# A change to a kernel

A Trainium2 kernel in raw Bass. Each change is traced through the code before it is run; then its result is given, and at the end why.

## The inputs

From the reference program:

~~~python
kernel_name = 'mk_adaln_d1_jaxref_r8_78a280'
~~~

The reference program's inputs, by name, type and shape:

~~~text
L0_attn_x: float32 [16, 256, 128]
L0_attn_time_decay: float32 [1, 1, 128]
L0_attn_time_first: float32 [1, 1, 128]
L0_attn_time_mix_k: float32 [1, 1, 128]
L0_attn_time_mix_v: float32 [1, 1, 128]
L0_attn_time_mix_r: float32 [1, 1, 128]
L0_attn_Wk: float32 [128, 128]
L0_attn_Wv: float32 [128, 128]
L0_attn_Wr: float32 [128, 128]
L0_attn_Wo: float32 [128, 128]
L0_ffn_gate_w: float32 [8, 128]
L0_ffn_w1: float32 [8, 512, 128]
L0_ffn_w2: float32 [8, 128, 512]
L0_ffn_w3: float32 [8, 512, 128]
L0_c: float32 [16, 128]
L0_wmod: float32 [128, 768]
~~~

## The kernel

This version passes the check below. Parts that the changes do not touch are left out, as marked.

~~~python
from contextlib import ExitStack
import concourse.bass as bass
from concourse import mybir
F32 = mybir.dt.float32
F32R = mybir.dt.float32r
BF16 = mybir.dt.bfloat16
I32 = mybir.dt.int32
U32 = mybir.dt.uint32
ALU = mybir.AluOpType
ACT = mybir.ActivationFunctionType
AX_X = mybir.AxisListType.X
P = 128
B, T, C = 16, 256, 128
TOKENS = B * T
E, F = 8, 512
FB = F // P
CHUNK = 512
SEQS = CHUNK // T
TILES = CHUNK // P
NCH = TOKENS // CHUNK
PAIRT = 2 * TILES
REGION = TOKENS + P
DUMMY = E * REGION
# ... lines 24 to 31 stand in the diff
NOWHERE = 1 << 20
EPS = 1e-5
JITTER2 = 0.02
assert (2 * TOKENS + E * (P - 1)) // P <= NT and NT % RING == 0
def bc(ap, axis, n):
    u = ap.unsqueeze(axis)
    shape = list(u.shape)
    shape[axis] = n
    return u.to_broadcast(shape)
def block_program(nc, x_d, par_d, wproj_d, gatew_d, w1_d, w3_d, w2_d, cT_d, wmod_d, out_d):
    with ExitStack() as ctx:
        def sb(name, shape, dt=F32):
            return ctx.enter_context(nc.sbuf_tensor(name, shape, dt))
        sems = {}
        def S(name):
            if name not in sems:
                sems[name] = ctx.enter_context(nc.semaphore(name))
            return sems[name]
        rows_d = nc.dram_tensor("expert_rows", [DUMMY + P, ROW], F32, kind="Internal").ap()
        y_d = nc.dram_tensor("choice_rows", [2 * TOKENS, C], F32, kind="Internal").ap()
        gates_d = nc.dram_tensor("gate_scratch", [B, 2 * C], F32, kind="Internal").ap()
        bank = [ctx.enter_context(nc.psum_tensor(f"bank{i}", [P, 512], F32)) for i in range(8)]
        pK, pV, pR, pXn, pXn2, pBack, pAttn, pSmall = bank
        pGate, pUp, pHt, pXt, pY = bank[0:2], bank[2:4], bank[4:6], bank[6], bank[7]
        pLogit = pSmall[:, 0:TILES * E]
        pRank = pAttn[:, 0:PAIRT * E]
        pCount = pAttn[:, 128:128 + E]
        ident = sb("ident", [P, P])
        before = sb("before", [P, P], BF16)
# ... lines 61 to 64 left out
        wproj = sb("wproj", [P, 4, C])
        wnow = sb("wnow", [P, 3, C])
        wprev = sb("wprev", [P, 3, C])
# ... lines 68 to 75 left out
        wmod = sb("wmod", [P, 6 * C])
        mods = sb("mods", [P, 4, B])
        gsign = sb("gsign", [B, 2 * C])
        gabs = sb("gabs", [B, 2 * C])
        graw = sb("graw", [B, 2 * C])
        gone = sb("gone", [B, 2 * C])
        gfix = sb("gfix", [B, 2 * C])
        gates = sb("gates", [P, B, 2, C])
        wog = sb("wog", [P, B, C])
# ... lines 85 to 87 left out
        prio = sb("prio", [P, E])
# ... lines 89 to 94 left out
        arena = sb("arena", [P, 16 * CHUNK + 2])
# ... lines 96 to 108 left out
        xs = sb("xs", [P, TOKENS // P, C])
# ... lines 110 to 114 left out
        bn2 = sb("bn2", [P, TILES, 6])
        mv2 = sb("mv2", [P, TILES, 2])
        lnv2 = sb("lnv2", [P, TILES])
        rstd2 = sb("rstd2", [P, TILES])
        xn = sb("xn", [P, TILES, C])
        xn2 = sb("xn2", [P, TILES, C])
        hT = sb("hT", [P, 2, SEQS, T + 1])
        h2T = sb("h2T", [P, CHUNK])
        pmax = sb("pmax", [P, SEQS, T + 1])
        z = carve(CHUNK)
        fac = carve(2, 5, CHUNK)
        fv = carve(CHUNK)
        state = carve(2, CHUNK + 1)
        mean = carve(2, CHUNK)
        rabs = sb("rabs", [P, CHUNK])
        rexp = sb("rexp", [P, CHUNK])
        lden = sb("lden", [P, CHUNK])
        garg = sb("garg", [P, CHUNK])
        gfac = sb("gfac", [P, CHUNK])
        yT = sb("yT", [P, CHUNK])
        hrow = sb("hrow", [P, 2, 2, 2, TILES, ROW])
        LL = sb("LL", [P, 2, PAIRT, E])
        top = sb("top", [P, 2, PAIRT])
        eq = sb("eq", [P, 2, PAIRT, E])
        pick = sb("pick", [P, 2, PAIRT, E])
        pbest = sb("pbest", [P, 2, PAIRT])
        hot = sb("hot", [P, 2, PAIRT, E])
        hots = sb("hots", [P, PAIRT, E], BF16)
# ... lines 143 to 145 left out
        keep = sb("keep", [P, 2, PAIRT, E])
        dexp = sb("dexp", [P, 2, PAIRT, E])
        kexp = sb("kexp", [P, 2, PAIRT, E])
        ksum = sb("ksum", [P, 2, PAIRT])
        base = sb("base", [P, E])
        pos = sb("pos", [P, PAIRT, E])
# ... lines 152 to 169 left out
        X = [sb(f"X{i}", [P, ROW]) for i in range(RING)]
# ... lines 171 to 175 left out
        yy = [sb(f"yy{i}", [P, C]) for i in range(RING)]
        ych = [w[:].rearrange("p (k c) -> p k c", c=C) for w in (w1, w3)]
        seq2 = lambda ap: ap.rearrange("p (s t) -> p s t", s=SEQS)
        til = lambda ap: ap.rearrange("p (k c) -> p k c", k=TILES)
        def settle(eng):
            eng.sem_inc(S(f"settled_{eng.engine.name}"), 1)
        block = ctx.enter_context(nc.Block())
        def front(step):
# ... lines 184 to 186 left out
            with step.engine.Fori(0, (NCH - 4) // 2, 1) as i:
                step.loop = i
                step(i * 2 + 2)
                step(i * 2 + 3, odd=True)
            for c in range(NCH - 2, NCH + 1):
                step(c, odd=c == NCH - 1)
        def step_kind(c):
            flat = isinstance(c, int)
            return flat and c == 0, not flat or c < NCH - 1, not flat or c < NCH - 2, not flat or c < NCH
        SINGLE = NCH // 2 - 2
        ROUNDS = SINGLE + 4
# ... lines 198 to 202 left out
        def pair_of(r):
            return r if r < SINGLE else SINGLE + (r - SINGLE) // 2
        def par_of(c, odd):
            return c % 2 if isinstance(c, int) else int(odd)
        def round_of(c, loop, odd):
            if isinstance(c, int):
                return None if c < 3 else c - (NCH - 2) + SINGLE
            return loop if odd else None
        @block.sync
        def _(sp):
            xv = x_d.rearrange("b (h p) c -> p (b h) c", p=P)
            cut = 2 * TILES
            sp.dma_start(xs[:, 0:cut, :], xv[:, 0:cut, :]).then_inc(S("x_head"), 16)
# ... lines 216 to 219 left out
            sp.dma_start(xs[:, cut:, :], xv[:, cut:, :]).then_inc(S("x_rest"), 16)
# ... lines 221 to 232 left out
            for e in range(E):
                row = sp.value_load(ends_row[0:1, e:e + 1], min_val=e * REGION, max_val=e * REGION + TOKENS)
                sp.dma_start(rows_d[bass.ds(row, P), :], padrow[:]).then_inc(S("pads_landed"), 16)
            sp.wait_ge(S("dummy_stored"), 16)
            sp.wait_ge(S("pads_landed"), 16 * E)
            sp.wait_ge(S("rows_landed"), PAIR_DMAS * NCH // 2)
            sp.wait_ge(S("table_ready"), 1)
            def load_tile(j, b):
                row = sp.value_load(table[0:1, 0, bass.ds(j, 1)], min_val=0, max_val=DUMMY)
                sp.dma_start(X[b][:], rows_d[bass.ds(row, P), :]).then_inc(S(f"tile_loaded{b}"), 16)
# ... lines 243 to 251 left out
            for c in range(NCH):
                for g in range(2):
                    sp.dma_start(ych[g][:, c * TILES:(c + 1) * TILES, :],
                                 yv[:, g, c * TILES:(c + 1) * TILES, :]).then_inc(S(f"y_loaded{c}"), 16)
            ov = out_d.rearrange("b (h p) c -> p (b h) c", p=P)
            for c in range(NCH):
                sp.wait_ge(S("out_ready"), c + 1)
                sp.dma_start(ov[:, c * TILES:(c + 1) * TILES, :],
                             xs[:, c * TILES:(c + 1) * TILES, :]).then_inc(S("out_stored"), 16)
            sp.wait_ge(S("out_stored"), 16 * NCH)
        @block.gpsimd
        def _(pool):
            pool.memset(ident[:], 0.0).then_inc(S("blank"), 1)
# ... lines 265 to 267 left out
            pool.affine_select(out=ident[:], in_=ident[:], compare_op=ALU.not_equal, fill=1.0, base=0,
                               pattern=[[-1, P]], channel_multiplier=1).then_inc(S("ident_ready"), 1)
            pool.affine_select(out=before[:], in_=before[:], compare_op=ALU.is_gt, fill=0.0, base=0,
                               pattern=[[1, P]], channel_multiplier=-1).then_inc(S("before_ready"), 1)
            fl = dict(allow_small_or_imprecise_dtypes=True)
            pool.iota(prio[:], [[-1, E]], base=E, channel_multiplier=0, **fl).then_inc(S("tables"), 1)
            pool.iota(ereg[:], [[REGION, E]], base=0, channel_multiplier=0, **fl).then_inc(S("tables"), 1)
            pool.iota(eoff[:], [[F, E]], base=0, channel_multiplier=0, **fl).then_inc(S("tables"), 1)
            pool.iota(base[:], [[REGION, E]], base=0, channel_multiplier=0, **fl).then_inc(S("tables"), 1)
            pool.iota(thr[:], [[P, TOKENS // P]], base=0, channel_multiplier=0, **fl).then_inc(S("tables"), 1)
            pool.iota(pcol[:, 0:1], [[0, 1]], base=0, channel_multiplier=1, **fl).then_inc(S("tables"), 1)
            pool.iota(pcol[:, 1:2], [[0, 1]], base=0, channel_multiplier=P, **fl).then_inc(S("tables"), 1)
            pool.iota(ids[:], [[TOKENS, 2], [P, TOKENS // P]], base=0, channel_multiplier=1).then_inc(S("ids_ready"), 1)
            pool.memset(padrow[:], 0.0).then_inc(S("padrow_ready"), 1)
            pool.wait_ge(S("padrow_ready"), 1)
            pool.iota(padrow[:, C:C + 1].bitcast(I32), [[0, 1]], base=NOWHERE, channel_multiplier=0)\
                .then_inc(S("padrow_ready"), 1)
            pool.wait_ge(S("gates_loaded"), 16)
            pool.wait_ge(S("par_loaded"), 32)
            pool.tensor_tensor(wog[:], bc(wproj[:, 3, :], 1, B), gates[:, :, 0, :], ALU.mult)\
                .then_inc(S("wog_ready"), 1)
            pool.wait_ge(S("ids_ready"), 1)
            def address(q):
                for h in range(2):
                    m = pool.tensor_copy(hrow[:, q % 2, h, :, :, C].bitcast(I32),
                                         ids[:, :, q * PAIRT + h * TILES:q * PAIRT + (h + 1) * TILES])
                m.then_inc(S("dest_ready"), 1)
            address(0)
            address(1)
# ... lines 297 to 302 stand in the diff
                w = window(r)
                for t in range(w.start, w.stop):
                    for g in range(2):
                        pool.indirect_dma_start(
                            rows_d, bass.IndirectOffsetOnAxis(ap=places[:, g, t:t + 1].bitcast(U32), axis=0),
                            hrow[:, q % 2, t // TILES, g, t % TILES, :], None).then_inc(S("rows_landed"), 16)
                if r < SINGLE:
                    pool.wait_ge(S("rows_landed"), PAIR_DMAS * (q + 1))
                    address(q + 2)
            with pool.Fori(0, NT // RING, 1) as i:
                for b in range(RING):
                    pool.wait_ge(S("y_ready"), i * RING + (b + 1))
                    settle(pool)
                    pool.indirect_dma_start(
                        y_d, bass.IndirectOffsetOnAxis(ap=X[b][:, C:C + 1].bitcast(U32), axis=0), yy[b][:], None,
                        bounds_check=2 * TOKENS - 1, oob_is_err=False).then_inc(S(f"y_landed{b}"), 16)
        @block.tensor
        def _(pe):
            pe.wait_ge(S("cond_loaded"), 32)
            pe.wait_ge(S("csilu_ready"), 1)
            for n, j in enumerate((0, 1, 3, 4)):
                pe.matmul(pAttn[:, n * B:(n + 1) * B], wmod[:, j * C:(j + 1) * C], csilu[:], start=True, stop=True)
            for n, j in enumerate((2, 5)):
                m = pe.matmul(pBack[0:B, n * C:(n + 1) * C], csilu[:], wmod[:, j * C:(j + 1) * C],
# ... lines 327 to 329 left out
            def turn1(c, first=False):
# ... lines 331 to 333 left out
                for k in range(TILES):
                    m = pe.transpose(pXn[:, k * P:(k + 1) * P], xn[:, k, :], ident[:])
                m.then_inc(S("xnT_ready"), 1)
            def project(n, buf, dst, done):
                pe.matmul(seq2(dst[:]), wnow[:, n, :], hT[:, buf, :, 1:], start=True, stop=False)
                pe.matmul(seq2(dst[:]), wprev[:, n, :], hT[:, buf, :, 0:T], start=False, stop=True).then_inc(S(done), 1)
            def proj_k(c, buf, first=False):
# ... lines 341 to 343 left out
                project(0, buf, pK, "k_ready")
            def proj_v(c, buf, first=False):
                if not first:
                    pe.wait_ge(S("vprods_ready"), c)
                project(1, buf, pV, "v_ready")
            def proj_r(c, buf, first=False):
                if not first:
                    pe.wait_ge(S("garg_ready"), c)
                project(2, buf, pR, "r_ready")
            def ranks(r):
                pe.wait_ge(S("hots_ready"), r + 1)
                w = window(r)
                n = w.stop - w.start
                hv = hots[:, w, :].rearrange("p t e -> p (t e)")
                pe.matmul(pRank[:, 0:n * E], before[:], hv, start=True, stop=False)
                for d in range(1, n):
                    m = pe.matmul(pRank[:, d * E:n * E], ones[:], hv[:, 0:(n - d) * E], start=False, stop=d == n - 1)
# ... lines 361 to 363 left out
            def step(c, odd=False):
                is0, has1, has2, has = step_kind(c)
                nxt = 1 - par_of(c, odd)
                if has1:
                    proj_k(c + 1, nxt)
                if not is0:
                    pe.wait_ge(S("xn2_ready"), c)
                    for k in range(TILES):
                        m = pe.transpose(pXn2[:, k * P:(k + 1) * P], xn2[:, k, :], ident[:])
                    m.then_inc(S("xn2T_ready"), 1)
                r = round_of(c, step.loop, odd)
                if r is not None:
# ... lines 376 to 378 left out
                if not is0:
# ... lines 380 to 386 left out
                    for k in range(TILES):
                        m = pe.transpose(pBack[:, k * P:(k + 1) * P], h2T[:, k * P:(k + 1) * P], ident[:])
                    m.then_inc(S("back_ready"), 1)
                if has2:
                    turn1(c + 2)
                if has:
                    pe.wait_ge(S("yT_ready"), c + 1)
                    for k in range(TILES):
                        m = pe.matmul(pAttn[:, k * P:(k + 1) * P], yT[:, k * P:(k + 1) * P],
                                      wog[:, bass.ds(c * SEQS + k // (TILES // SEQS), 1), :],
# ... lines 397 to 412 left out
            ranks(ROUNDS - 1)
            pe.wait_ge(S("plan_ready"), 1)
            for n in range(2):
                m = pe.transpose(pSmall[0:1, 256 + n * NT:256 + (n + 1) * NT], plan[0:NT, n:n + 1], ident[0:NT, 0:NT])
# ... lines 417 to 420 left out
            def turn_x(j, b, u, first=False):
# ... lines 422 to 424 left out
                pe.transpose(pXt[:, 0:P], X[b][:, 0:C], ident[:]).then_inc(S("tile_turned"), 1)
            def weights_of(j):
                return pe.value_load(table[0:1, 1, bass.ds(j, 1)], min_val=0, max_val=(E - 1) * F)
            def gate_up(j, b, off, first=False):
# ... lines 429 to 432 left out
                for dst, high, low, done in ((pGate, w1h, w1, "gate_ready"), (pUp, w3h, w3, "up_ready")):
                    wh, wl = (t[:, bass.ds(off, F)].bitcast(F32R) for t in (high, low))
# ... lines 435 to 437 left out
            def turn_h(j, b, first=False):
# ... lines 439 to 441 left out
                for k in range(FB):
                    m = pe.transpose(pHt[b % 2][:, k * P:(k + 1) * P], hh[b % 2][:, k * P:(k + 1) * P], ident[:])
                m.then_inc(S("h_turned"), 1)
            def down(j, b, off, first=False):
# ... lines 446 to 448 left out
                for k in range(FB):
                    m = pe.matmul(pY[:, 0:C], hhT[b % 2][:, k * P:(k + 1) * P], w2[:, bass.ds(off + k * P, P)],
                                  start=k == 0, stop=k == FB - 1)
                m.then_inc(S("down_ready"), 1)
            def loads(j):
                return 16 * (j // RING + 1)
            def tile_step(s, b, offs, i=None):
                flat = isinstance(s, int)
                if not flat or s < NT:
                    gate_up(s, b, offs[0], first=flat and s < 2)
                if (not flat or s + 1 < NT) and b < RING - 1:
                    offs[1] = weights_of(s + 1)
                if not flat or s + 1 < NT:
                    turn_x(s + 1, (b + 1) % RING, loads(s + 1) if flat else i * 16 + 32 + 16 * ((b + 1) // RING))
                if not flat or 0 <= s - 1 < NT:
                    turn_h(s - 1, (b - 1) % RING, first=flat and s < 3)
                if not flat or s >= 2:
                    down(s - 2, (b - 2) % RING, offs[-2] if -2 in offs else weights_of(s - 2), first=flat and s < 3)
                return {k - 1: v for k, v in offs.items()}
            turn_x(0, 0, loads(0), first=True)
            offs = {0: weights_of(0)}
            for s in range(RING):
                offs = tile_step(s, s, offs)
            with pe.Fori(0, NT // RING - 2, 1) as i:
                offs = {0: weights_of(i * RING + RING)}
                for b in range(RING):
                    offs = tile_step(i * RING + (RING + b), b, offs, i)
# ... lines 476 to 487 stand in the diff
            act.wait_ge(S("cond_loaded"), 32)
            act.activation(cexp[:], cT[:], ACT.Exp, scale=-1.0).then_inc(S("cexp_ready"), 1)
            act.wait_ge(S("par_loaded"), 32)
            act.activation(edecay[:], par[:, 0:1], ACT.Exp).then_inc(S("edecay_ready"), 1)
            act.wait_ge(S("eps_ready"), 1)
            def inv_std(c, mv, lnv, rstd, moments, logged, ready):
                act.wait_ge(S(moments), c + 1)
                act.activation(lnv[:], mv[:, :, 1], ACT.Ln, bias=eps[:, 0:1]).then_inc(S(logged), 1)
                act.wait_ge(S(logged), c + 1)
                act.activation(rstd[:], lnv[:], ACT.Exp, scale=-0.5).then_inc(S(ready), 1)
            def std1(c):
                inv_std(c, mv1, lnv1, rstd1, "moments1_ready", "lnv1_ready", "rstd1_ready")
            def std2(c):
                inv_std(c, mv2, lnv2, rstd2, "moments2_ready", "lnv2_ready", "rstd2_ready")
            def norm(c, dst, rstd, shift, ready):
                for k in range(TILES):
                    m = act.activation(dst[:, k, :], xs[:, bass.ds(c * TILES + k, 1), :], ACT.Identity,
                                       scale=rstd[:, k:k + 1], bias=shift[:, k:k + 1])
                m.then_inc(S(ready), 1)
            def norm1(c):
                act.wait_ge(S("shift1_ready"), c + 1)
                norm(c, xn, rstd1, shift1, "xn_ready")
            def factors(c, buf, n):
                act.wait_ge(S("z_ready"), c + 1)
                plus, minus = ((edecay[:, 0:1], wdecay[:, 0:1]), (par[:, 1:2], first_neg[:, 0:1]))[n]
                pair = fac[:, buf, 2 * n:2 * n + 2, :]
# ... lines 514 to 517 left out
            def modulate1(c, buf, first=False):
# ... lines 519 to 521 left out
                for s in range(SEQS):
                    m = act.activation(hT[:, buf, s, 1:], pXn[:, s * T:(s + 1) * T], ACT.Identity,
                                       scale=mods[:, 1, bass.ds(c * SEQS + s, 1)],
                                       bias=mods[:, 0, bass.ds(c * SEQS + s, 1)])
                m.then_inc(S("hT_ready"), 1)
            def modulate2(c):
                act.wait_ge(S("xn2T_ready"), c + 1)
                for s in range(SEQS):
                    m = act.activation(h2T[:, s * T:(s + 1) * T], pXn2[:, s * T:(s + 1) * T], ACT.Identity,
                                       scale=mods[:, 3, bass.ds(c * SEQS + s, 1)],
                                       bias=mods[:, 2, bass.ds(c * SEQS + s, 1)])
                m.then_inc(S("h2T_ready"), 1)
            def step(c, odd=False):
                is0, has1, has2, has = step_kind(c)
                buf = par_of(c, odd)
                if has2:
                    std1(c + 2)
                if not is0:
                    std2(c - 1)
                if has:
                    factors(c, buf, 1)
                if has2:
                    norm1(c + 2)
                if has:
# ... lines 546 to 549 left out
                if not is0:
                    modulate2(c - 1)
                r = round_of(c, step.loop, odd)
                if r is not None:
                    likely(r)
                if has:
                    act.wait_ge(S("den_ready"), c + 1)
                    act.activation(lden[:], mean[:, 0, :], ACT.Ln).then_inc(S("lden_ready"), 1)
                    act.wait_ge(S("garg_ready"), c + 1)
                    act.activation(gfac[:], garg[:], ACT.Exp).then_inc(S("gfac_ready"), 1)
                if has1:
                    factors(c + 1, 1 - buf, 0)
                if has2:
                    modulate1(c + 2, buf)
                if not is0:
                    flat = isinstance(c, int)
                    pair = (c - 1) // 2 if flat else step.loop + int(odd)
                    half = (c - 1) % 2 if flat else int(not odd)
                    parity = pair % 2 if flat else step.loop * -1 + 1 if odd else step.loop
                    act.wait_ge(S("back_ready"), c)
                    act.wait_ge(S("dest_ready"), pair + 1)
                    act.activation(hrow[:, bass.ds(parity, 1), half, :, :, 0:C].squeeze(1),
                                   bc(til(pBack[:]), 1, 2), ACT.Copy).then_inc(S("rows_ready"), 1)
            def likely(r):
                act.wait_ge(S("dif_ready"), r + 1)
                w = window(r)
                act.activation(dexp[:, :, w, :], dif[:, :, w, :], ACT.Exp).then_inc(S("dexp_ready"), 1)
# ... lines 577 to 587 left out
            likely(ROUNDS - 1)
            act.wait_ge(S("x1_ready"), NCH)
# ... lines 590 to 598 left out
            def weigh(j, b):
                act.wait_ge(S("down_ready"), j + 1)
                act.activation(yy[b][:], pY[:, 0:C], ACT.Copy, scale=X[b][:, C + 1:C + 2]).then_inc(S("y_ready"), 1)
            def tile_step(s, b):
                flat = isinstance(s, int)
                if not flat or s < NT:
                    silu(s, b, first=flat and s < 2)
                if not flat or s >= 2:
                    weigh(s - 2, (b - 2) % RING)
            for s in range(RING):
                tile_step(s, s)
            with act.Fori(0, NT // RING - 2, 1) as i:
                for b in range(RING):
                    tile_step(i * RING + (RING + b), b)
            for s in range(NT - RING, NT + 2):
                tile_step(s, s % RING)
        @block.vector
        def _(dve):
            dve.memset(eps[:], EPS).then_inc(S("eps_ready"), 1)
            dve.memset(hT[:, :, :, 0], 0.0)
            dve.memset(pmax[:, :, 0], NEG)
            dve.memset(state[:, :, 0], 0.0)
            dve.memset(ones8[:], 1.0).then_inc(S("edges_ready"), 1)
            dve.wait_ge(S("cexp_ready"), 1)
            dve.tensor_scalar_add(cinv[:], cexp[:], 1.0).then_inc(S("cond"), 1)
            dve.wait_ge(S("cond"), 1)
# ... lines 625 to 634 stand in the diff
                    m = dve.bn_aggr(mv[:, k, :], bn[:, k, :])
# ... lines 636 to 643 stand in the diff
                    .then_inc(S(ready), 1)
            def shift1_(c, first=False):
# ... lines 646 to 656 stand in the diff
            shift1_(0, first=True)
            dve.wait_ge(S("mods_ready"), 1)
            mp = pAttn[:, 0:4 * B].rearrange("p (m b) -> p m b", m=4)
            for m_, one in ((0, 0.0), (1, 1.0), (2, 0.0), (3, 1.0)):
                m = dve.tensor_scalar_add(mods[:, m_, :], mp[:, m_, :], one)
            m.then_inc(S("mods_fixed"), 1)
            gp = pBack[0:B, 0:2 * C]
            dve.tensor_scalar(gsign[:], gp, 0.0, 2.0, ALU.is_ge, ALU.mult).then_inc(S("gate_parts"), 1)
            dve.tensor_copy(graw[:], gp).then_inc(S("gate_parts"), 1)
            dve.wait_ge(S("gate_parts"), 2)
            dve.scalar_tensor_tensor(gabs[:], graw[:], -1.0, graw[:], ALU.mult, ALU.max).then_inc(S("gate_parts"), 1)
            dve.tensor_scalar_add(gone[:], gsign[:], -1.0).then_inc(S("gate_parts"), 1)
            dve.wait_ge(S("gate_parts"), 4)
            dve.scalar_tensor_tensor(gfix[:], gabs[:], 0.25, gone[:], ALU.max, ALU.mult).then_inc(S("gfix_ready"), 1)
            dve.wait_ge(S("par_loaded"), 32)
            for n in range(3):
                m = dve.tensor_scalar(wnow[:, n, :], wproj[:, n, :], par[:, 2 + n:3 + n], None, ALU.mult)
            m.then_inc(S("wnow_ready"), 1)
            dve.wait_ge(S("edecay_ready"), 1)
            dve.tensor_scalar(first_neg[:], par[:, 1:2], -1.0, None, ALU.mult).then_inc(S("wdecay_ready"), 1)
            dve.tensor_scalar(wdecay[:], edecay[:], -1.0, None, ALU.mult).then_inc(S("wdecay_ready"), 1)
            dve.wait_ge(S("wnow_ready"), 1)
            dve.tensor_tensor(wprev[:], wproj[:, 0:3, :], wnow[:], ALU.subtract).then_inc(S("proj_ready"), 1)
            stats1(1)
            shift1_(1)
            dve.wait_ge(S("edges_ready"), 1)
            dve.wait_ge(S("wdecay_ready"), 2)
            dve.wait_ge(S("tables"), 7)
            def decay_args(c):
                dve.wait_ge(S("k_ready"), c + 1)
                for s in range(SEQS):
                    m = dve.tensor_tensor_scan(pmax[:, s, 1:], wdecay[:, 0:1].to_broadcast([P, T]),
                                               pK[:, s * T:(s + 1) * T], NEG, ALU.add, ALU.max)
# ... lines 690 to 776 stand in the diff
                if is0:
# ... lines 778 to 806 stand in the diff
                        .then_inc(S("garg_ready"), 1)
                if not is0:
                    half = (c - 1) % 2 if isinstance(c, int) else int(not odd)
# ... lines 810 to 816 stand in the diff
                    dve.tensor_tensor(yT[:], mean[:, 1, :], gfac[:], ALU.mult).then_inc(S("yT_ready"), 1)
                if not is0:
                    dve.wait_ge(S("logits_read"), c)
# ... lines 820 to 827 stand in the diff
            def link(m):
                made[0] += 1
                m.then_inc(S("plan_step"), 1)
                dve.wait_ge(S("plan_step"), made[0])
            dve.tensor_copy(ends_row[:], base[0:1, :]).then_inc(S("ends_ready"), 1)
            link(dve.tensor_tensor(cnt[:], base[:], ereg[:], ALU.subtract))
            link(dve.tensor_tensor(more[:], bc(cnt[:], 2, TOKENS // P), bc(thr[:], 1, E), ALU.is_gt))
            link(dve.tensor_reduce(ntile[:], more[:], AX_X, ALU.add))
            link(dve.tensor_tensor_scan(tend[:], ones8[:], ntile[:], 0.0, ALU.mult, ALU.add))
            link(dve.tensor_tensor(tstart[:], tend[:], ntile[:], ALU.subtract))
            link(dve.tensor_scalar(started[:], tstart[:], pcol[:, 0:1], None, ALU.is_le))
            link(dve.tensor_scalar(ended[:], tend[:], pcol[:, 0:1], None, ALU.is_le))
            link(dve.tensor_tensor(inside[:], started[:], ended[:], ALU.subtract))
            link(dve.scalar_tensor_tensor(rbase[:], tstart[:], -float(P), ereg[:], ALU.mult, ALU.add))
            link(dve.tensor_scalar(rowv[:], rbase[:], pcol[:, 1:2], None, ALU.add))
            link(dve.tensor_tensor(prod[:, 0, :], inside[:], rowv[:], ALU.mult))
            link(dve.tensor_tensor(prod[:, 1, :], inside[:], eoff[:], ALU.mult))
            link(dve.tensor_reduce(sums[:], prod[:], AX_X, ALU.add))
            dve.tensor_copy(plan[:, 1:2], sums[:, 1:2])
            dve.scalar_tensor_tensor(plan[:, 0:1], ended[:, E - 1:E], float(DUMMY), sums[:, 0:1],
                                     ALU.mult, ALU.add).then_inc(S("plan_ready"), 1)
            dve.wait_ge(S("planT_ready"), 1)
            dve.tensor_copy(table[:].rearrange("p n t -> p (n t)"), pSmall[0:1, 256:256 + 2 * NT])\
                .then_inc(S("table_ready"), 1)
            for n, (w, high) in enumerate(((w1, w1h), (w3, w3h))):
                dve.wait_ge(S("high_ready"), n + 1)
                dve.tensor_tensor(w[:].bitcast(F32R), w[:], high, ALU.subtract).then_inc(S("split_ready"), 1)
            def take_x(j, b, first=False):
# ... lines 856 to 860 left out
                dve.tensor_tensor(xTl[b % 2][:].bitcast(F32R), pXt[:, 0:P], xTh[b % 2][:], ALU.subtract).then_inc(S("xT_ready"), 1)
            def hidden(j, b, first=False):
# ... lines 863 to 866 left out
                dve.tensor_tensor(hh[b % 2][:], sg[b % 2][:], pUp[b % 2][:], ALU.mult).then_inc(S("h_ready"), 1)
            def take_h(j, b, first=False):
                dve.wait_ge(S("h_turned"), j + 1)
                if not first:
                    dve.wait_ge(S("down_ready"), j - 1)
                dve.tensor_copy(hhT[b % 2][:], pHt[b % 2][:]).then_inc(S("hT_done"), 1)
            def tile_step(s, b):
                flat = isinstance(s, int)
                if not flat or s + 1 < NT:
                    take_x(s + 1, (b + 1) % RING, first=flat and s < 1)
                if not flat or s < NT:
                    hidden(s, b, first=flat and s < 2)
                if not flat or s >= 1:
                    take_h(s - 1, (b - 1) % RING, first=flat and s < 3)
            take_x(0, 0, first=True)
            for s in range(RING):
                tile_step(s, s)
            with dve.Fori(0, NT // RING - 2, 1) as i:
                for b in range(RING):
                    tile_step(i * RING + (RING + b), b)
            for s in range(NT - RING, NT + 1):
                tile_step(s, s % RING)
            def chunk_of(t, c):
                return t[:, c * TILES:(c + 1) * TILES, :]
# ... lines 891 to 906 stand in the diff
                if n >= 1:
                    dve.wait_ge(S("ygated"), n)
                    xc = chunk_of(xs, n - 1)
                    dve.tensor_tensor(xc, xc, chunk_of(ych[0], n - 1), ALU.add).then_inc(S("out_ready"), 1)
def kernel(L0_attn_x, L0_attn_time_decay, L0_attn_time_first, L0_attn_time_mix_k, L0_attn_time_mix_v,
           L0_attn_time_mix_r, L0_attn_Wk, L0_attn_Wv, L0_attn_Wr, L0_attn_Wo, L0_ffn_gate_w, L0_ffn_w1,
           L0_ffn_w2, L0_ffn_w3, L0_c, L0_wmod):
    import numpy as np
    import concourse.bacc as bacc
    from concourse.bass_utils import run_bass_kernel_spmd
    a = np.asarray
    arrays = {
        "x": a(L0_attn_x),
        "par": np.stack([a(v).reshape(-1) for v in (L0_attn_time_decay, L0_attn_time_first, L0_attn_time_mix_k,
                                                    L0_attn_time_mix_v, L0_attn_time_mix_r)], 1),
        "wproj": np.stack([a(w).T for w in (L0_attn_Wk, L0_attn_Wv, L0_attn_Wr, L0_attn_Wo)], 1),
        "gatew": a(L0_ffn_gate_w).T,
        "w1": a(L0_ffn_w1).transpose(2, 0, 1).reshape(P, E * F),
        "w3": a(L0_ffn_w3).transpose(2, 0, 1).reshape(P, E * F),
        "w2": a(L0_ffn_w2).reshape(E, C, FB, P).transpose(3, 0, 2, 1).reshape(P, E * F),
        "cT": a(L0_c).T,
        "wmod": a(L0_wmod),
    }
    arrays = {k: np.ascontiguousarray(v) for k, v in arrays.items()}
# ... lines 931 to 933 left out
    out = nc.dram_tensor("out", (B, T, C), F32, kind="ExternalOutput").ap()
# ... lines 935 to 937 left out
~~~

## The check

Each version is built for the chip and then run in the instruction-level simulator with its race detector on. The run must end, and the outputs must be finite and agree with the reference within bounds. A version can fail by a data race, a semaphore race, a deadlock, NaN or inf, wrong values, a read of memory that it has not written, or a refusal by the build. The simulator fills memory that was never written with NaN and refuses most reads of bytes that still belong to an earlier tile. The race detector takes semaphore waits and drains, with what follows from them, as order. Queue order serves between TensorE's matmuls and transposes, except in the row-tile case below; on another engine it does not order a compute instruction's write after an earlier compute instruction's read, whatever the distance. It also counts as data races, when nothing orders them, two engines on one PSUM bank and 32-partition quadrant, reads included; two matmuls from different row tiles of one tiling mode into one bank and quadrant; and two Pool instructions in which different Q7 cores both read or both write the same 16 partitions, the cores being counted from each operand's start partition. A wait on an engine's compute instruction covers its earlier compute instructions. Most reads of SBUF or PSUM bytes last written under another tensor's name are refused, padding included.

## Change 1, to the kernel above

~~~diff
--- before.py
+++ after.py
@@ -24,8 +24,6 @@
 ROW = C + 2
 NT = 72
 RING = 8
-PE_SUMS = (1, 2, 4, 5, 7)
-DVE_SUMS = tuple(c for c in range(NCH) if c not in PE_SUMS)
 PAIR_DMAS = 16 * 2 * PAIRT
 NEG = -1e38
 DROP = -3e38
@@ -297,6 +295,7 @@
             pool.wait_ge(S("dest_ready"), 2)
             for r in range(ROUNDS):
                 pool.wait_ge(S("slots_ready"), r + 1)
+                pool.wait_ge(S("weights_ready"), r + 1)
                 pool.wait_ge(S("rows_ready"), r * 2 + 2 if r < SINGLE else SINGLE + r + 1)
                 q = pair_of(r)
                 places = slot_last if q == NCH // 2 - 1 else slot
@@ -476,12 +475,6 @@
             offs = {0: weights_of(NT - RING)}
             for s in range(NT - RING, NT + 2):
                 offs = tile_step(s, s % RING, offs)
-            for c in PE_SUMS:
-                pe.wait_ge(S(f"y_loaded{c}"), 32)
-                for g in range(2):
-                    m = pe.matmul(bank[c][:], ident[:], ych[g][:, c * TILES:(c + 1) * TILES, :],
-                                  start=g == 0, stop=g == 1)
-                m.then_inc(S("ysum_pe"), 1)
         @block.scalar
         def _(act):
             act.preload_act_table_set("natural_log_exp_and_others")
@@ -625,10 +618,12 @@
             dve.reciprocal(cinv[:], cinv[:]).then_inc(S("cond"), 1)
             dve.wait_ge(S("cond"), 2)
             dve.tensor_tensor(csilu[:], cT[:], cinv[:], ALU.mult).then_inc(S("csilu_ready"), 1)
-            def stats(c, bn, mv, told, ready):
+            def stats(c, bn, mv, told, ready, r=None, k=0):
                 for k in range(TILES):
                     m = dve.bn_stats(bn[:, k, :], xs[:, bass.ds(c * TILES + k, 1), :])
                 m.then_inc(S(told), 1)
+                if r is not None:
+                    route(r, k)
                 dve.wait_ge(S(told), c + 1)
                 settle(dve)
                 for k in range(TILES):
@@ -636,8 +631,8 @@
                 m.then_inc(S(ready), 1)
             def stats1(c):
                 stats(c, bn1, mv1, "stats1", "moments1_ready")
-            def stats2(c):
-                stats(c, bn2, mv2, "stats2", "moments2_ready")
+            def stats2(c, r, k):
+                stats(c, bn2, mv2, "stats2", "moments2_ready", r, k)
             def shift(c, sh, mv, rstd, known, ready):
                 dve.wait_ge(S(known), c + 1)
                 dve.scalar_tensor_tensor(sh[:], mv[:, :, 0], -1.0, rstd[:], ALU.mult, ALU.mult)\
@@ -646,11 +641,13 @@
                 if not first:
                     dve.wait_ge(S("xn_ready"), c)
                 shift(c, shift1, mv1, rstd1, "rstd1_ready", "shift1_ready")
-            def norm2(c):
+            def norm2(c, r, k):
                 dve.wait_ge(S("rstd2_ready"), c + 1)
-                for k in range(TILES):
-                    m = dve.tensor_scalar(xn2[:, k, :], xs[:, bass.ds(c * TILES + k, 1), :], mv2[:, k, 0:1],
-                                          rstd2[:, k:k + 1], ALU.subtract, ALU.mult)
+                for t in range(TILES):
+                    m = dve.tensor_scalar(xn2[:, t, :], xs[:, bass.ds(c * TILES + t, 1), :], mv2[:, t, 0:1],
+                                          rstd2[:, t:t + 1], ALU.subtract, ALU.mult)
+                    if t == TILES // 2:
+                        route(r, k)
                 m.then_inc(S("xn2_ready"), 1)
             dve.wait_ge(S("x_head"), 16)
             stats1(0)
@@ -690,87 +687,104 @@
                 m.then_inc(S("pmax_ready"), 1)
                 dve.wait_ge(S("pmax_ready"), c + 1)
                 dve.tensor_tensor(seq2(z[:]), seq2(pK[:]), pmax[:, :, 0:T], ALU.subtract).then_inc(S("z_ready"), 1)
-            def states(c, buf):
+            def states(c, buf, r, k):
                 f1, f2 = fac[:, buf, 0, :], fac[:, buf, 1, :]
                 dve.wait_ge(S("facs_ready"), c * 2 + 1)
                 dve.wait_ge(S("v_ready"), c + 1)
-                dve.tensor_tensor(fv[:], f2, pV[:], ALU.mult).then_inc(S("fv_ready"), 1)
+                dve.tensor_tensor(fv, f2, pV[:], ALU.mult).then_inc(S("fv_ready"), 1)
+                route(r, k)
                 dve.tensor_tensor_scan(state[:, 0, 1:], f1, f2, 0.0, ALU.mult, ALU.add)
+                route(r, k + 1)
                 dve.wait_ge(S("fv_ready"), c + 1)
-                dve.tensor_tensor_scan(state[:, 1, 1:], f1, fv[:], 0.0, ALU.mult, ALU.add)\
+                dve.tensor_tensor_scan(state[:, 1, 1:], f1, fv, 0.0, ALU.mult, ALU.add)\
                     .then_inc(S("states_ready"), 1)
-            def means(c, buf):
+                route(r, k + 2)
+            def means(c, buf, r, k):
                 e1, e2, ev = (fac[:, buf, n, :] for n in range(2, 5))
                 dve.wait_ge(S("facs_ready"), c * 2 + 2)
                 dve.tensor_tensor(ev, e2, pV[:], ALU.mult).then_inc(S("vprods_ready"), 1)
+                route(r, k)
                 dve.wait_ge(S("states_ready"), c + 1)
-                dve.tensor_tensor(mean[:], bc(e1, 1, 2), state[:, :, 0:CHUNK], ALU.mult).then_inc(S("old_ready"), 1)
+                dve.tensor_tensor(mean, bc(e1, 1, 2), state[:, :, 0:CHUNK], ALU.mult).then_inc(S("old_ready"), 1)
+                route(r, k + 1)
                 dve.wait_ge(S("vprods_ready"), c + 1)
                 dve.wait_ge(S("old_ready"), c + 1)
-                dve.tensor_tensor(mean[:], mean[:], fac[:, buf, 3:5, :], ALU.add).then_inc(S("mean_ready"), 1)
+                dve.tensor_tensor(mean, mean, fac[:, buf, 3:5, :], ALU.add).then_inc(S("mean_ready"), 1)
+                route(r, k + 2)
                 dve.wait_ge(S("mean_ready"), c + 1)
                 dve.wait_ge(S("rexp_ready"), c + 1)
                 dve.scalar_tensor_tensor(mean[:, 0, :], rexp[:], 1.0, mean[:, 0, :], ALU.add, ALU.mult)\
                     .then_inc(S("den_ready"), 1)
-            ROUTE = 17
-            def route_link(r, at):
-                n = [at]
-                def link(m):
-                    n[0] += 1
-                    m.then_inc(S("route_step"), 1)
-                    dve.wait_ge(S("route_step"), r * ROUTE + n[0])
-                return link
-            def choose(r, g):
-                link = route_link(r, 5 * g)
+                route(r, k + 3)
+            ROUTE = 14
+            def route(r, k):
+                if r is None:
+                    return
                 w = window(r)
                 n = w.stop - w.start
+                if k:
+                    dve.wait_ge(S("route_step"), r * ROUTE + k)
+                g, part = (0, k + 1) if k < 5 else (1, k - 5)
                 logit, best, pri, chosen = LL[:, g, w, :], top[:, g, w], pick[:, g, w, :], hot[:, g, w, :]
-                if g:
-                    link(dve.scalar_tensor_tensor(logit, hot[:, 0, w, :], DROP, LL[:, 0, w, :], ALU.mult, ALU.add))
-                link(dve.tensor_reduce(best, logit, AX_X, ALU.max))
-                link(dve.tensor_tensor(eq[:, g, w, :], logit, bc(best, 2, E), ALU.is_equal))
-                link(dve.tensor_tensor(pri, eq[:, g, w, :], bc(prio[:], 1, n), ALU.mult))
-                link(dve.tensor_reduce(pbest[:, g, w], pri, AX_X, ALU.max))
-                link(dve.tensor_tensor(chosen, pri, bc(pbest[:, g, w], 2, E), ALU.is_equal))
-                if not g:
-                    return
                 logits, d, lm, kp, mg = (t[:, :, w, :] for t in (LL, dif, lim, keep, mag))
                 topb = bc(top[:, :, w], 3, E)
-                dve.tensor_tensor(hots[:, w, :], hot[:, 0, w, :], hot[:, 1, w, :], ALU.add).then_inc(S("hots_ready"), 1)
-                dve.tensor_tensor(d, logits, topb, ALU.subtract).then_inc(S("dif_ready"), 1)
-                link(dve.scalar_tensor_tensor(mg, logits, -1.0, logits, ALU.mult, ALU.max))
-                link(dve.tensor_tensor(lm, mg, topb, ALU.max))
-                dve.wait_ge(S("dif_ready"), r + 1)
-                link(dve.scalar_tensor_tensor(kp, lm, -JITTER2, d, ALU.mult, ALU.is_le))
+                if part == 0:
+                    m = dve.scalar_tensor_tensor(logit, hot[:, 0, w, :], DROP, LL[:, 0, w, :], ALU.mult, ALU.add)
+                elif part == 1:
+                    m = dve.tensor_reduce(best, logit, AX_X, ALU.max)
+                elif part == 2:
+                    m = dve.tensor_tensor(eq[:, g, w, :], logit, bc(best, 2, E), ALU.is_equal)
+                elif part == 3:
+                    m = dve.tensor_tensor(pri, eq[:, g, w, :], bc(prio[:], 1, n), ALU.mult)
+                elif part == 4:
+                    m = dve.tensor_reduce(pbest[:, g, w], pri, AX_X, ALU.max)
+                elif part == 5:
+                    m = dve.tensor_tensor(chosen, pri, bc(pbest[:, g, w], 2, E), ALU.is_equal)
+                elif part == 6:
+                    dve.tensor_tensor(hots[:, w, :], hot[:, 0, w, :], hot[:, 1, w, :], ALU.add)\
+                        .then_inc(S("hots_ready"), 1)
+                    dve.tensor_tensor(d, logits, topb, ALU.subtract).then_inc(S("dif_ready"), 1)
+                    m = dve.scalar_tensor_tensor(mg, logits, -1.0, logits, ALU.mult, ALU.max)
+                elif part == 7:
+                    m = dve.tensor_tensor(lm, mg, topb, ALU.max)
+                elif part == 8:
+                    dve.wait_ge(S("dif_ready"), r + 1)
+                    m = dve.scalar_tensor_tensor(kp, lm, -JITTER2, d, ALU.mult, ALU.is_le)
+                m.then_inc(S("route_step"), 1)
+            STAGES = 14
             def place(r):
-                link = route_link(r, 14)
                 w = window(r)
                 n = w.stop - w.start
                 dve.wait_ge(S("ranks_ready"), r + 1)
-                link(dve.tensor_tensor(pos[:, w, :], pRank[:, 0:n * E].rearrange("p (t e) -> p t e", e=E),
-                                       bc(base[:], 1, n), ALU.add))
+                dve.tensor_tensor(pos[:, w, :], pRank[:, 0:n * E].rearrange("p (t e) -> p t e", e=E),
+                                  bc(base[:], 1, n), ALU.add).then_inc(S("pos_ready"), 1)
                 dve.tensor_tensor(base[:], base[:], pCount, ALU.add).then_inc(S("ranks_read"), 1)
+                dve.wait_ge(S("pos_ready"), r + 1)
                 dve.tensor_tensor(hpos[:, :, w, :], hot[:, :, w, :], bc(pos[:, w, :], 1, 2), ALU.mult)\
                     .then_inc(S("hpos_ready"), 1)
             def weigh(r):
-                link = route_link(r, 15)
                 w = window(r)
                 flat = isinstance(r, int)
                 last = flat and pair_of(r) == NCH // 2 - 1
+                dve.wait_ge(S("route_step"), r * ROUTE + STAGES)
                 dve.wait_ge(S("dexp_ready"), r + 1)
-                link(dve.tensor_tensor(kexp[:, :, w, :], keep[:, :, w, :], dexp[:, :, w, :], ALU.mult))
-                link(dve.tensor_reduce(ksum[:, :, w], kexp[:, :, w, :], AX_X, ALU.add))
+                dve.tensor_tensor(kexp[:, :, w, :], keep[:, :, w, :], dexp[:, :, w, :], ALU.mult)\
+                    .then_inc(S("kexp_ready"), 1)
                 dve.wait_ge(S("dest_ready"), r + 2 if not flat else min(r + 2, NCH // 2))
-                settle(dve)
-                parity = pair_of(r) % 2 if flat else r
-                for h in range(w.start // TILES, w.stop // TILES):
-                    dve.reciprocal(hrow[:, bass.ds(parity, 1), h, :, :, C + 1].squeeze(1),
-                                   ksum[:, :, h * TILES:(h + 1) * TILES])
                 dve.wait_ge(S("hpos_ready"), r + 1)
                 with nc.allow_low_precision(reason="row numbers are whole and under 2**24"):
                     dve.tensor_reduce((slot_last if last else slot)[:, :, w], hpos[:, :, w, :], AX_X, ALU.add)\
                         .then_inc(S("slots_ready"), 1)
+                dve.wait_ge(S("kexp_ready"), r + 1)
+                dve.tensor_reduce(ksum[:, :, w], kexp[:, :, w, :], AX_X, ALU.add).then_inc(S("ksum_ready"), 1)
+                dve.wait_ge(S("ksum_ready"), r + 1)
                 dve.wait_ge(S("ranks_read"), r + 1)
+                settle(dve)
+                parity = pair_of(r) % 2 if flat else r
+                for h in range(w.start // TILES, w.stop // TILES):
+                    m = dve.reciprocal(hrow[:, bass.ds(parity, 1), h, :, :, C + 1].squeeze(1),
+                                       ksum[:, :, h * TILES:(h + 1) * TILES])
+                m.then_inc(S("weights_ready"), 1)
             def step(c, odd=False):
                 is0, has1, has2, has = step_kind(c)
                 r = round_of(c, step.loop, odd)
@@ -778,29 +792,36 @@
                     dve.wait_ge(S("x_rest"), 16)
                 if has2:
                     stats1(c + 2)
+                early = 1 if has else 10
+                for k in range(early):
+                    route(r, k)
                 if not is0:
                     dve.wait_ge(S("attn_ready"), c)
                     xc = xs[:, bass.ds((c - 1) * TILES, TILES), :]
                     dve.tensor_tensor(xc, xc, til(pAttn[:]), ALU.add).then_inc(S("x1_ready"), 1)
+                    route(r, early)
                     dve.wait_ge(S("x1_ready"), c)
                     settle(dve)
-                    stats2(c - 1)
-                if r is not None:
-                    choose(r, 0)
+                    stats2(c - 1, r, early + 1)
                 if has:
-                    states(c, par_of(c, odd))
-                if has2:
-                    shift1_(c + 2)
-                if not is0:
-                    norm2(c - 1)
-                if r is not None:
-                    choose(r, 1)
-                if has:
-                    means(c, par_of(c, odd))
+                    route(r, 3)
+                    states(c, par_of(c, odd), r, 4)
+                    if has2:
+                        shift1_(c + 2)
+                    route(r, 7)
+                    if not is0:
+                        norm2(c - 1, r, 8)
+                    route(r, 9)
+                    means(c, par_of(c, odd), r, 10)
+                else:
+                    norm2(c - 1, r, 12)
+                    route(r, 13)
                 if has1:
                     decay_args(c + 1)
                 if r is not None:
                     place(r)
+                if r is not None and not has:
+                    weigh(r)
                 if has:
                     dve.wait_ge(S("lden_ready"), c + 1)
                     dve.scalar_tensor_tensor(garg[:], pR[:], 0.0, lden[:], ALU.min, ALU.subtract)\
@@ -810,7 +831,7 @@
                     dve.wait_ge(S("logits_ready"), c)
                     dve.tensor_copy(LL[:, 0, half * TILES:(half + 1) * TILES, :],
                                     pLogit.rearrange("p (t e) -> p t e", e=E)).then_inc(S("logits_read"), 1)
-                if r is not None:
+                if r is not None and has:
                     weigh(r)
                 if has:
                     dve.wait_ge(S("gfac_ready"), c + 1)
@@ -820,8 +841,8 @@
             step.engine = dve
             decay_args(0)
             front(step)
-            for g in range(2):
-                choose(ROUNDS - 1, g)
+            for k in range(STAGES):
+                route(ROUNDS - 1, k)
             place(ROUNDS - 1)
             weigh(ROUNDS - 1)
             made = [0]
@@ -891,16 +912,11 @@
             for n in range(-1, NCH + 1):
                 if 0 <= n < NCH:
                     y0 = chunk_of(ych[0], n)
-                    if n in PE_SUMS:
-                        dve.wait_ge(S("ysum_pe"), PE_SUMS.index(n) + 1)
-                        total = til(bank[n][:])
-                    else:
-                        dve.wait_ge(S("ysum"), DVE_SUMS.index(n) + 1)
-                        total = y0
+                    dve.wait_ge(S("ysum"), n + 1)
                     gb = bc(gates[:, n * SEQS:(n + 1) * SEQS, 1, :], 2, TILES // SEQS)
                     split = lambda t: t.rearrange("p (s k) c -> p s k c", s=SEQS)
-                    dve.tensor_tensor(split(y0), split(total), gb, ALU.mult).then_inc(S("ygated"), 1)
-                if n + 1 in DVE_SUMS:
+                    dve.tensor_tensor(split(y0), split(y0), gb, ALU.mult).then_inc(S("ygated"), 1)
+                if n + 1 < NCH:
                     dve.wait_ge(S(f"y_loaded{n + 1}"), 32)
                     y0 = chunk_of(ych[0], n + 1)
                     dve.tensor_tensor(y0, y0, chunk_of(ych[1], n + 1), ALU.add).then_inc(S("ysum"), 1)
~~~

### Trace

1. Hunks in order.
 - `PE_SUMS` and `DVE_SUMS` are removed.
 - Pool gains a wait on `weights_ready` before the scatter of `hrow` rows.
 - PE loses its final matmuls into `bank[c]` and the `ysum_pe` increments.
 - `stats` gains `r=None, k=0` and a `route(r, k)` call. `stats2` passes them on.
 - `norm2` gains `r, k`, renames its loop variable to `t`, and calls `route` at `t == 2`.
 - `states` and `means` use `fv` and `mean` without `[:]` and get interleaved `route` calls.
 - `choose` becomes `route(r, k)` with 14 numbered parts and `ROUTE = 14` on `route_step`.
 - `place` and `weigh` use `pos_ready`, `kexp_ready`, `ksum_ready` and `weights_ready`. The reciprocals into `hrow` now follow the slots reduction.
 - `step` distributes the route indices. The tail runs `route(ROUNDS - 1, k)` for 14 values.
 - The final sums all go to DVE through `ysum`.

2. Constants: TOKENS = 4096, CHUNK = 512, so NCH = 8, TILES = 4, SINGLE = 2 and ROUNDS = 6. The `Fori` has 2 trips, covering c = 2, 3 and then 4, 5. Then c = 6, 7, 8 run flat. `round_of` gives rounds 0 and 1 at the odd loop steps c = 3 and 5, rounds 2, 3, 4 at c = 6, 7, 8, and round 5 in the tail.

3. Removed constants: does any printed line still name `PE_SUMS`? The PE loop and both DVE uses are gone. The new DVE tail adds for n + 1 = 0..7, giving `ysum` 1..8, and gating trip n waits `ysum` >= n + 1. The trip for n = -1 produced the first one. At n = 7 the wait is 8, produced at n = 6. `y_loaded` at 32 matches two DMAs of 16. This hunk closes.

4. Pool and `hrow`: the scatter of round r reads column C + 1, written by `dve.reciprocal`. `weights_ready` is incremented once a round by the last reciprocal, and Pool waits for r + 1. A wait on an engine's compute instruction covers the engine's earlier compute instructions, so both halves are covered. Closed. Before overwriting that column, DVE still waits `dest_ready`, now ahead of the slots reduction but in program order before the reciprocals.

5. `fv` and `mean` come from `carve`, whose body is left out. `fac` and `mean` are indexed directly in the printed lines. No fault is shown by dropping `[:]`.

6. The intended route sequence: `part` is k + 1 for k < 5 (parts 1..5, g = 0) and k - 5 for k = 5..13 (parts 0..8, g = 1). That is 14 instructions, each ending in `m.then_inc(S("route_step"), 1)`, matching `ROUTE`. Each call with k > 0 first waits `r * ROUTE + k`, so it needs exactly k earlier calls in the round. In a step with `has`, the arguments at call sites are 0, then 1, `early + 1` = 2 through `stats2`, 3, 4, 5, 6, 7, 8, 9, 10, 11, 12, 13. With c = 8 they are 0..9, 10, 11, 12, 13. At the call sites both lists are complete.

7. Does the value survive inside each callee? In `norm2` the loop is `for t in range(TILES)`, so `route(r, k)` keeps its argument. `states` and `means` have no loop over k. In `stats` the signature is `def stats(c, bn, mv, told, ready, r=None, k=0):` and the body opens with `for k in range(TILES):` around `dve.bn_stats(bn[:, k, :], ...)`. The loop variable is the parameter itself. After four trips k is 3. The next lines are `if r is not None:` and `route(r, k)`, so the call is `route(r, 3)` whatever was passed.

8. Does that hurt on the first steps? `stats1` passes no r, so nothing is routed there. At c = 1 and 2, `round_of` gives None and `stats2(c - 1, None, ...)` skips the call. The first affected trip is c = 3 in the loop, i = 0, r = 0.

9. That trip by hand, r = 0, `route_step` at 0:
 - `early` = 1, and `route(0, 0)` issues part 1, the reduce into `top`. The count reaches 1.
 - The x1 addition is followed by `route(r, early)` = `route(0, 1)`: wait 1, issue part 2. The count reaches 2.
 - `dve.wait_ge(S("x1_ready"), 3)`, settle, then `stats2`: four `bn_stats`, then `route(0, 3)`.
 - `route` executes `dve.wait_ge(S("route_step"), 0 * 14 + 3)`. Only two increments have been issued.

10. Could some other increment raise the count to 3? In the printed code `route_step` is incremented only at the end of `route`, on DVE. The next one stands behind the blocked wait on the same engine, whose instruction stream waits in program order. The previous round contributes nothing, because this is round 0. The wait can never be met. Other engines then stop too: ACT needs `moments2_ready` in `std2`, PE needs `xn2_ready`, and Pool needs `slots_ready`.

11. Would c = 8 be affected as well? There the passed value is 11 and becomes 3, a wait already met, so part 4 of g = 0 would be repeated, and part 6 skipped. That trip is never reached.

12. Is an earlier race possible? `route(0, 0)` now sits before the x1 addition. It reads `LL[:, 0, w, :]`, whose last copy in step 2 was followed by `dve.wait_ge(S("logits_read"), c)` in that step. It writes `top`, which no earlier round read. Part 2 waits for it before reading `top`. These accesses are ordered, and the blocked wait comes before `hots`, `place` or `weigh` is reached in any round.

13. The remaining new waits have matching counts: `pos_ready`, `kexp_ready` and `ksum_ready` each get one increment a round against r + 1. `weigh` waits `r * 14 + 14`, consistent with the intended count. They do not affect the first failure.

14. Weighing: the shadowed `k` in `stats` makes DVE wait for a third increment that only DVE's own later instruction could supply. This holds on every schedule and strikes in the first routed step. No race or value fault was found ahead of it. The forecast is a hang at c = 3, round 0.

Verdict before the run: it deadlocks (chance of passing: 2 in 100).

### Result

The version deadlocked.

~~~text
DeadlockException: Deadlock detected!
simulate(): machine quiescent with 18 timeline(s) still parked — deadlock:
  Core 0: DVE waits for an instruction of its own.
  The program has branches, so an instruction said to be still to come may never run.
  Core 0: DVE is stuck at I-3925 (TensorReduce, kernel.py:740): route_step (Sem223) is 2 and must be >= 3. 
~~~

## Trying a fix

Step 7 found it: the loop in `stats` rebinds `k`, so `route` at c = 3 waits for 3 while `route_step` is 2. Separately, `place` now writes `base` before waiting for the `pos` addition that reads it, a write after read that step 13 missed; both are mended.

~~~diff
--- before.py
+++ after.py
@@ -620,6 +620,6 @@
             dve.tensor_tensor(csilu[:], cT[:], cinv[:], ALU.mult).then_inc(S("csilu_ready"), 1)
             def stats(c, bn, mv, told, ready, r=None, k=0):
-                for k in range(TILES):
-                    m = dve.bn_stats(bn[:, k, :], xs[:, bass.ds(c * TILES + k, 1), :])
+                for t in range(TILES):
+                    m = dve.bn_stats(bn[:, t, :], xs[:, bass.ds(c * TILES + t, 1), :])
                 m.then_inc(S(told), 1)
                 if r is not None:
@@ -759,6 +759,6 @@
                 dve.tensor_tensor(pos[:, w, :], pRank[:, 0:n * E].rearrange("p (t e) -> p t e", e=E),
                                   bc(base[:], 1, n), ALU.add).then_inc(S("pos_ready"), 1)
+                dve.wait_ge(S("pos_ready"), r + 1)
                 dve.tensor_tensor(base[:], base[:], pCount, ALU.add).then_inc(S("ranks_read"), 1)
-                dve.wait_ge(S("pos_ready"), r + 1)
                 dve.tensor_tensor(hpos[:, :, w, :], hot[:, :, w, :], bc(pos[:, w, :], 1, 2), ALU.mult)\
                     .then_inc(S("hpos_ready"), 1)
~~~

With `t` as the loop variable, `stats2` passes 2 at a `has` step and 11 at c = 8, so each round makes its 14 calls in order. The earlier `pos_ready` wait orders the read of `base` before its overwrite and still precedes the `hpos` product; its producer is already issued, so no deadlock comes of it. What remains is the interplay of the later `hots_ready` with left-out waits on PE and ACT, never reached before. A pass is likely. Chance of passing: 86 in 100.

The patched version passed the check.

The run confirms that the version with both hunks passes; it was not run on a chip. Renaming the loop variable in `stats` cures the deadlock and keeps the interleaving. The `place` hunk was never tested alone, so the race on `base` stays unproven by a run. It gives up issuing the `base` addition ahead of the `pos_ready` wait. Renaming the parameter `k` of `stats` would have served as well.

## Why change 1 failed

The deciding rule comes from the code: a loop variable overwrites a parameter of the same name, and stage k needs k earlier increments in its round, all from the same engine.

Before the change, `stats` had the same loop over `k`, but it took no stage and never used the value that the `bn_stats` loop left there: the `bn_aggr` loop sets `k` anew.

The Trainium skill's page Debugging Trainium Hangs lists unsatisfiable semaphore waits as a cause of kernel hangs, so a chip would hang too (not run).

The trace in hindsight. Steps 7 and 9 decided it and hold.

Step 1 is false in "`choose` becomes `route(r, k)` with 14 numbered parts": the parts are numbered 0 to 8, nine branches used over 14 calls. Step 6 has these part numbers right, but its "14 instructions" is false: the 14 calls issue 14 increments of `route_step` and 16 instructions, since part 6 issues three.

Step 13 checked only counts and missed an order in `place`: nothing stood between the read of `base` and its overwrite on DVE, where the old `link` wait had stood. By the check's rule on a write after a read that is a data race. The hang came first, and the patched version passed with the wait moved, so no run showed the race by itself. Step 5 rested on the left-out body of `carve`; the pass bears it out. Step 10's stopping of the other engines fits the 18 parked timelines, of which the message names only DVE's.

To carry over. When a change threads a stage number into a helper that already loops, check that no loop variable reuses the parameter's name before the number is used, then count increments against the first wait.
